# A change to a kernel

A Trainium2 kernel in raw Bass. Each change is traced through the code before it is run; then its result is given, and at the end why.

## The inputs

From the reference program:

~~~python
kernel_name = 'mk_decoder_preln_d2_seqx_r8_6b60b1'
~~~

The reference program's inputs, by name, type and shape:

~~~text
x: float32 [8, 256, 128]
ctx_1024: float32 [8, 256, 128]
L0_attn_Wq: float32 [128, 128]
L0_attn_Wk: float32 [128, 8]
L0_attn_Wv: float32 [128, 8]
L0_attn_Wo: float32 [128, 128]
L0_xattn_Wq: float32 [128, 128]
L0_xattn_bq: float32 [128]
L0_xattn_Wk: float32 [128, 128]
L0_xattn_bk: float32 [128]
L0_xattn_Wv: float32 [128, 128]
L0_xattn_bv: float32 [128]
L0_xattn_Wo: float32 [128, 128]
L0_xattn_bo: float32 [128]
L0_ffn_router_w: float32 [8, 128]
L0_ffn_w1: float32 [8, 512, 128]
L0_ffn_b1: float32 [8, 512]
L0_ffn_w2: float32 [8, 128, 512]
L0_ffn_b2: float32 [8, 128]
L1_attn_in_proj_w: float32 [384, 128]
L1_attn_in_proj_b: float32 [384]
L1_attn_out_proj_w: float32 [128, 256]
L1_attn_out_proj_b: float32 [128]
L1_attn_dyn_w: float32 [240, 128]
L1_attn_dyn_b: float32 [240]
L1_xattn_w_q: float32 [128, 128]
L1_xattn_w_kv: float32 [128, 256]
L1_xattn_w_proj: float32 [128, 128]
L1_xattn_w_rel: float32 [1, 16]
L1_ffn_scale: float32 [128]
L1_ffn_centroids: float32 [8, 128]
L1_ffn_up_w: float32 [8, 128, 512]
L1_ffn_down_w: float32 [8, 256, 128]
~~~

## The kernel

This version passes the check below. Parts that the changes do not touch are left out, as marked.

~~~python
from contextlib import ExitStack, contextmanager
import concourse.bass as bass
from concourse import mybir
F32 = mybir.dt.float32
BF16 = mybir.dt.bfloat16
I32 = mybir.dt.int32
ALU = mybir.AluOpType
ACT = mybir.ActivationFunctionType
AX = mybir.AxisListType
P = 128
B, S, D = 8, 256, 128
H, HD = 16, 8
TILES = B * S // P
HALVES = S // P
# ... lines 15 to 18 left out
QUAD = 4
NQUAD = H // QUAD
SLOTS = 6
ROWS_QK = SLOTS * HD
ROW_REL = ROWS_QK
ROWS_MAX = 96
ROW_M = 96
# ... lines 26 to 31 stand in the diff
    def sem(nm):
        taken.append(nc.alloc_semaphore(f"{name}_{nm}"))
        return taken[-1]
    yield sem
    with nc.Block() as block:
        @block.gpsimd
        def _(pool):
            nc.clear_and_free_semaphores(taken)
def newton_rsqrt(pool, done, base, var, gain, eps, y, t):
    k = 0
    def step(ins):
        nonlocal k
        ins.then_inc(done, 1)
        k += 1
        pool.wait_ge(done, base + k)
    step(pool.tensor_scalar(t[0], var, gain, eps, ALU.mult, ALU.add))
    step(pool.tensor_scalar(y.bitcast(I32), t[0].bitcast(I32), -0.5, RSQRT_SEED, ALU.mult, ALU.add))
    for _ in range(4):
        step(pool.tensor_tensor(t[1], y, y, ALU.mult))
        step(pool.tensor_tensor(t[1], t[1], t[0], ALU.mult))
        step(pool.tensor_scalar(t[1], t[1], -0.5, 1.5, ALU.mult, ALU.add))
# ... lines 53 to 78 stand in the diff
    with ExitStack() as ctx:
        def sb(nm, shape, dt):
            return ctx.enter_context(nc.sbuf_tensor(f"{name}_{nm}", shape, dt))
        def ps(nm, shape):
            return ctx.enter_context(nc.psum_tensor(f"{name}_{nm}", shape, F32))
        sem = ctx.enter_context(phase_semaphores(nc, name))
        bn = sb("bn", [P, HALVES, 6], F32)
        mv = sb("mv", [P, HALVES, 2], F32)
        nt = [sb(f"nt{i}", [P, HALVES], F32) for i in range(2)]
        rstd = sb("rstd", [P, HALVES], F32)
        xn = sb("xn", [P, HALVES, D], F32)
        xnT = [sb(f"xnT{i}", [P, S], F32) for i in range(2)]
# ... lines 91 to 110 stand in the diff
            if lay.get("bq") is not None:
                for k in ("bq", "bk", "bv"):
                    w[k] = sb(f"{k}{i}", [P, 1], F32)
                w["bo"] = sb(f"bo{i}", [P, 1, D], F32)
                w["bvw"] = sb(f"bvw{i}", [P, P], F32)
            W.append(w)
# ... lines 117 to 127 stand in the diff
        s_bvw = sem("s_bvw")
        s_bo_mm = sem("s_bo_mm")
        s_bo = sem("s_bo")
        s_rel = sem("s_rel")
        s_relrows = sem("s_relrows")
# ... lines 133 to 138 left out
        s_xnT = sem("s_xnT")
        s_qk_mm = sem("s_qk_mm")
        s_qk = sem("s_qk")
        s_part = sem("s_part")
        s_parts = sem("s_parts")
        s_spill = sem("s_spill")
        s_load = [sem("s_load0"), sem("s_load1")]
        s_max_mm = sem("s_max_mm")
        s_max = sem("s_max")
        s_negm_mm = sem("s_negm_mm")
        s_mhi = sem("s_mhi")
        s_mlo = sem("s_mlo")
        s_mrows = sem("s_mrows")
        s_v_mm = sem("s_v_mm")
        s_v = sem("s_v")
        s_scores = sem("s_scores")
        s_exp = sem("s_exp")
        s_pv = sem("s_pv")
# ... lines 157 to 159 left out
        s_on = sem("s_on")
        s_ont_mm = sem("s_ont_mm")
        s_onT = sem("s_onT")
        s_out_mm = sem("s_out_mm")
        s_x = sem("s_x")
        STEPS = attention_steps(n)
        n_w = sum(4 + (4 if i in biased else 0) for i in range(len(layers))) + (rel is not None)
        def layer(v):
            return layers[v // B]
        def head_of(v, h):
            return 0 if layer(v)["mqa"] else h
# ... lines 171 to 176 stand in the diff
            return xnT[v % 2][:, :]
        block = ctx.enter_context(nc.Block())
        @block.sync
        def _(sp):
            for lay, w in zip(layers, W):
                for k in ("wq", "wk", "wv", "wo"):
                    sp.dma_start(w[k][:, :], lay[k]).then_inc(s_w, 16)
                if "bq" in w:
                    for k in ("bq", "bk", "bv"):
                        sp.dma_start(w[k][:, :], lay[k]).then_inc(s_w, 16)
# ... lines 187 to 225 stand in the diff
                        sp.wait_ge(s_load[1], loaded(v - 2, 1))
                    for qk, groups in ((0, ((0, 1, 3), (1, 1, 2), (2, 1, 1))), (1, ((0, 3, 1), (0, 2, 1), (0, 1, 1)))):
                        slot = 0
                        for part, many, times in groups:
                            src = parts[:, part:part + many, qk, :]
                            if times > 1:
                                src = parts[:, part:part + 1, qk, :].to_broadcast([P, times, S])
                            m = many * times
# ... lines 234 to 253 stand in the diff
            b1 = B * biased[0] if biased else 0
            for kind, v, k in STEPS:
                if kind == "stat":
                    pool.wait_ge(s_stat, v + 1)
                    if v >= 1:
# ... lines 259 to 265 stand in the diff
                    pool.tensor_tensor(parts[:, 1, :, :], qk32[:, :, :], parts[:, 0, :, :], ALU.subtract).then_inc(s_part, 1)
                    pool.tensor_tensor(r32[:, :, :], qk32[:, :, :], parts[:, 0, :, :], ALU.subtract).then_inc(s_part, 1)
                    pool.wait_ge(s_part, 2 * v + 2)
                    pool.tensor_tensor(parts[:, 2, :, :], r32[:, :, :], parts[:, 1, :, :], ALU.subtract).then_inc(s_parts, 1)
                    if v // B in biased:
                        xt = x_all[:, 2 * (v % B):2 * (v % B) + 2, :]
                        bo = W[v // B]["bo"][:, :, :].to_broadcast([P, HALVES, D])
                        if v == b1:
                            pool.wait_ge(s_bo, 1)
                        pool.wait_ge(s_norm, v + 1)
                        pool.tensor_tensor(xt, xt, bo, ALU.add).then_inc(s_xbias, 1)
        @block.scalar
        def _(act):
            for i in biased:
                act.wait_ge(s_w, 16 * n_w)
# ... lines 281 to 290 stand in the diff
                        act.wait_ge(s_spill, 96 * v)
                    w = W[v // B]
                    if "bq" in w:
# ... lines 294 to 325 stand in the diff
                    if v >= 1:
# ... lines 327 to 346 stand in the diff
                k = 1
                def step(ins):
                    nonlocal k
                    ins.then_inc(s_rel, 1)
                    k += 1
                    dve.wait_ge(s_rel, k)
                step(dve.tensor_scalar(wr[:, :], wr[:, :], 1.0 / SCALE, None, ALU.mult))
                step(dve.tensor_copy(wparts[:, 0, :], wr[:, :]))
# ... lines 355 to 366 stand in the diff
                    if v >= B:
                        dve.wait_ge(s_x, v - B + 1)
                    if v >= 1:
                        dve.wait_ge(s_newton, NEWTON_STEPS * v)
                        dve.wait_ge(s_norm, v)
                    for c in range(HALVES):
                        dve.bn_stats(bn[:, c, :], xt[:, c, :]).then_inc(s_bn, 1)
# ... lines 374 to 377 left out
                elif kind == "norm":
# ... lines 379 to 382 left out
                    for c in range(HALVES):
                        ins = dve.tensor_scalar(xn[:, c, :], xt[:, c, :], mv[:, c, 0:1], rstd[:, c:c + 1],
                                                ALU.subtract, ALU.mult)
                    ins.then_inc(s_norm, 1)
# ... lines 387 to 409 stand in the diff
                        dve.wait_ge(s_ont_mm, v)
# ... lines 411 to 489 stand in the diff
                        pe.wait_ge(s_oT, q // 2)
# ... lines 491 to 523 stand in the diff
CT = TILES // CHUNKS
CN = CT * P
E = 8
class Norm:
    def __init__(self, sb, ps, sem):
# ... lines 529 to 532 left out
        self.xnT = sb("xnT", [P, TILES * P], F32)
# ... lines 534 to 539 left out
        self.s_xnT = sem("s_xnT")
# ... lines 541 to 548 left out
def norm_rstd(pool, n, c, base=0, src=None, gain=1.0, eps=LN_EPS, out=None):
    src = n.mv[:, CT * c:CT * c + CT, 1] if src is None else src
    out = n.rstd[:, CT * c:CT * c + CT] if out is None else out
    newton_rsqrt(pool, n.s_newton, base, src, gain, eps, out, [t[:, :] for t in n.nt])
def norm_turn(pe, n, c, src, ident):
    pe.wait_ge(n.s_norm, c + 1)
    if c >= 2:
        pe.wait_ge(n.s_xnT, c - 1)
    for i in range(CT):
        ins = pe.transpose(n.turnP[c % 2][:, i * P:(i + 1) * P], src(i), ident[:, :])
    ins.then_inc(n.s_turn, 1)
def norm_copy(act, n, c):
    act.wait_ge(n.s_turn, c + 1)
    act.activation(n.xnT[:, c * CN:(c + 1) * CN], n.turnP[c % 2][:, :], ACT.Copy).then_inc(n.s_xnT, 1)
def ffn_phase(nc, name, x_all, ident, gated, experts, router, rms_scale, gate_scratch):
# ... lines 564 to 566 left out
    with ExitStack() as ctx:
        def sb(nm, shape, dt=F32):
            return ctx.enter_context(nc.sbuf_tensor(f"{name}_{nm}", shape, dt))
        def ps(nm, shape):
            return ctx.enter_context(nc.psum_tensor(f"{name}_{nm}", shape, F32))
        sem = ctx.enter_context(phase_semaphores(nc, name))
        n = Norm(sb, ps, sem)
        xn = sb("xn", [P, TILES, D])
# ... lines 575 to 583 left out
        at = sb("at", [P, TILES, 1])
# ... lines 585 to 616 left out
        s_spill = sem("s_spill")
# ... lines 618 to 627 left out
        s_x = sem("s_x")
# ... lines 629 to 632 left out
        def _(sp):
# ... lines 634 to 639 left out
            sp.dma_start(gate_scratch, gT[:, :]).then_inc(s_spill, 16)
            sp.wait_ge(s_spill, 16)
# ... lines 642 to 652 left out
        def _(pool):
# ... lines 654 to 661 left out
            if gated:
# ... lines 663 to 666 left out
                for c in range(CHUNKS):
                    xt = x_all[:, CT * c:CT * c + CT, :]
                    pool.wait_ge(s_xh, c + 1)
                    pool.tensor_tensor(xt, xt, xn[:, CT * c:CT * c + CT, :], ALU.add).then_inc(s_skip, 1)
        @block.scalar
        def _(act):
            if gated:
                for c in range(CHUNKS):
                    act.wait_ge(s_xh, c + 1)
                    for i in range(CT * c, CT * c + CT):
                        if i:
                            act.wait_ge(s_sq, i)
                        act.activation(sq[:, :], xn[:, i, :], ACT.Square, accum_out=ms[:, i:i + 1]).then_inc(s_sq, 1)
# ... lines 680 to 693 left out
            act.activation(gT[:, :], hP[0][:, 0:P], ACT.Copy).then_inc(s_act, 1)
            with act.Fori(0, PAIRS) as i:
                for u in range(U):
# ... lines 697 to 704 left out
                    else:
                        act.wait_ge(s_down, i * U + max(u - 1, 0) + 1)
                        for k in range(n_up):
                            e = u // CHUNKS
                            act.wait_ge(s_up, i * (U * n_up) + u * n_up + k + 1)
                            act.activation(hT[u % 2][:, k, :], hP[k][:, :], ACT.Gelu,
                                           bias=wts[e][:, 1024 + k:1025 + k]).then_inc(s_act, 1)
        @block.vector
        def _(dve):
# ... lines 714 to 721 left out
            if gated:
                dve.wait_ge(s_in, 32)
                for c in range(CHUNKS):
# ... lines 725 to 729 left out
                    for i in range(CT * c, CT * c + CT):
                        ins = dve.scalar_tensor_tensor(out=xs[c % 2][:, i % CT, :], in0=xn[:, i, :], scalar=rms[:, i:i + 1],
# ... lines 732 to 734 left out
            def step(ins):
                nonlocal k
                ins.then_inc(s_route, 1)
                k += 1
                dve.wait_ge(s_route, k)
            full = [P, TILES, E]
            io = iota[:, :, :].to_broadcast(full)
            def first_of(values, extreme, reduce, onehot):
# ... lines 743 to 748 left out
                ins = dve.tensor_tensor(onehot[:, :, :], io, at[:, :, :].to_broadcast(full), ALU.is_equal)
# ... lines 750 to 807 left out
            for c in range(CHUNKS):
# ... lines 809 to 811 left out
                xt = x_all[:, CT * c:CT * c + CT, :]
                dve.tensor_tensor(xt, hP[c][:, :].rearrange("p (t d) -> p t d", d=D), xt, ALU.add).then_inc(s_x, 1)
        @block.tensor
        def _(pe):
            src = (lambda c, i: xs[c % 2][:, i, :]) if gated else (lambda c, i: xn[:, CT * c + i, :])
# ... lines 817 to 879 left out
def across_phase(nc, name, x_all, ident, w_in, b_in, w_dyn, b_dyn, w_out, b_out):
    with ExitStack() as ctx:
        def sb(nm, shape, dt=F32):
            return ctx.enter_context(nc.sbuf_tensor(f"{name}_{nm}", shape, dt))
        def ps(nm, shape):
            return ctx.enter_context(nc.psum_tensor(f"{name}_{nm}", shape, F32))
        sem = ctx.enter_context(phase_semaphores(nc, name))
        n = Norm(sb, ps, sem)
        xn = [sb(f"xn{i}", [P, CT, D]) for i in range(2)]
# ... lines 889 to 910 left out
        outP = ps("outP", [P, D])
# ... lines 912 to 938 left out
        s_x = sem("s_x")
# ... lines 940 to 944 left out
        def _(sp):
# ... lines 946 to 952 left out
        def _(pool):
# ... lines 954 to 972 left out
        def _(act):
# ... lines 974 to 996 left out
        def _(dve):
# ... lines 998 to 1029 left out
            def tap_sum(half):
                dve.wait_ge(s_texp, half + 1)
                flat = trec[half][:, :, :, :].rearrange("p t h o -> p (t h) o")
                dve.tensor_reduce(flat, taps[half][:, :, :], AX.X, ALU.add).then_inc(s_tsum, 1)
                dve.wait_ge(s_tsum, half + 1)
                dve.reciprocal(flat, flat).then_inc(s_taps, 1)
            def scores(half):
                if half:
                    dve.wait_ge(s_weigh, T * half)
                for t in range(T):
# ... lines 1040 to 1045 left out
                    dve.tensor_tensor(product[t % 2][:, :, :], q, qkv[half][:, :, D:2 * D], ALU.mult).then_inc(s_prod, 1)
                    dve.wait_ge(s_prod, m + 1)
                    dve.tensor_reduce(score[:, t, :, :],
                                      product[t % 2][:, :, :].rearrange("p s (h d) -> p s h d", d=HD),
                                      AX.X, ALU.add).then_inc(s_score, 1)
            def softmax(half):
# ... lines 1052 to 1055 left out
                dve.tensor_reduce(astat[:, :, 0, :].rearrange("p t (h o) -> p t h o", o=1), by_source, AX.X, ALU.max).then_inc(s_amax, 1)
# ... lines 1057 to 1062 left out
                dve.tensor_reduce(arec[:, :, :, :], by_source, AX.X, ALU.add).then_inc(s_asum, 1)
                dve.wait_ge(s_asum, half + 1)
                dve.reciprocal(arec[:, :, :, :], arec[:, :, :, :]).then_inc(s_arec, 1)
            def weigh(half):
                for t in range(T):
# ... lines 1068 to 1073 left out
                    dve.tensor_tensor(product[t % 2][:, :, :].rearrange("p s (h d) -> p s h d", d=HD),
                                      qkv[half][:, :, 2 * D:].rearrange("p s (h d) -> p s h d", d=HD),
                                      w.to_broadcast([P, T, H, HD]), ALU.mult).then_inc(s_weigh, 1)
# ... lines 1077 to 1079 left out
            def normalise(half, j):
                g = 2 * half + j
                ts = slice(HT * j, HT * (j + 1))
                for c, (done, src, r, ready, out) in enumerate((
# ... lines 1084 to 1088 left out
                    dve.tensor_tensor(cat[:, ts, c, :].rearrange("p t (h d) -> p t h d", d=HD),
                                      src[:, :, :].rearrange("p t (h d) -> p t h d", d=HD),
                                      r[:, ts, :, :].to_broadcast([P, HT, H, HD]), ALU.mult).then_inc(out, 1)
            def residual(half):
                for t in range(T):
# ... lines 1094 to 1097 left out
                    xt = x_all[:, HALVES * t + half, :]
                    dve.tensor_tensor(xt, outP[:, :], xt, ALU.add).then_inc(s_x, 1)
# ... lines 1100 to 1114 left out
        def _(pe):
# ... lines 1116 to 1118 left out
            pe.wait_ge(n.s_xnT, CHUNKS)
            def into(m):
                half, t = divmod(m, T)
                at = (HALVES * t + half) * P
                if m >= 2:
                    pe.wait_ge(s_qkv, m - 1)
                pe.matmul(inP[m % 2][:, :], n.xnT[:, at:at + P], win[:, :], start=True, stop=True).then_inc(s_in_mm, 1)
            into(0)
            for m in range(HALVES * T):
# ... lines 1128 to 1133 left out
                pe.transpose(turnP[:, 0, :], qkv[half][:, t, 2 * D:], ident[:, :]).then_inc(s_vT_mm, 1)
# ... lines 1135 to 1138 left out
            pe.wait_ge(s_dyn, HALVES * T)
# ... lines 1140 to 1144 left out
            for half in range(HALVES):
# ... lines 1146 to 1152 left out
                for t in range(T):
# ... lines 1154 to 1162 left out
                    if m:
                        pe.wait_ge(s_x, m)
# ... lines 1165 to 1167 left out
def build_decoder(nc, a, out):
    with ExitStack() as ctx:
        def sb(name, shape, dt=F32):
            return ctx.enter_context(nc.sbuf_tensor(name, shape, dt))
        x_all = sb("x_all", [P, TILES, D])
        ident = sb("ident", [P, P])
# ... lines 1174 to 1178 left out
        with ExitStack() as kv:
            ctxT = kv.enter_context(nc.sbuf_tensor("ctxT_sb", [P, B * S], F32))
            with nc.Block() as block:
                @block.sync
                def _(sp):
# ... lines 1184 to 1187 left out
                def _(pool):
                    pool.memset(ident[:, :], 0.0).then_inc(s_ident, 1)
# ... lines 1190 to 1201 left out
        with ExitStack() as kv:
            ctxT = kv.enter_context(nc.sbuf_tensor("ctxT_sb1", [P, B * S], F32))
            with nc.Block() as block:
                @block.sync
                def _(sp):
# ... lines 1207 to 1211 left out
        with nc.Block() as block:
            @block.sync
            def _(sp):
                sp.dma_start(out.rearrange("(t p) d -> p t d", p=P), x_all[:, :, :]).then_inc(s_out, 16)
                sp.wait_ge(s_out, 16)
def kernel(**inputs):
# ... lines 1218 to 1226 left out
    w_kv = i["L1_xattn_w_kv"]
    arrays = {
# ... lines 1229 to 1234 left out
        "cross_bv": i["L0_xattn_bv"].reshape(D, 1), "cross_bo": i["L0_xattn_bo"],
        "router0": i["L0_ffn_router_w"].T,
        "experts0": np.concatenate([i["L0_ffn_w1"].transpose(0, 2, 1), blocks(i["L0_ffn_w2"].transpose(0, 2, 1)),
                                    blocks(i["L0_ffn_b1"][:, :, None]), blocks(i["L0_ffn_b2"][:, :, None])], -1),
        "across_in": i["L1_attn_in_proj_w"].T, "across_in_b": i["L1_attn_in_proj_b"],
# ... lines 1240 to 1246 stand in the diff
    arrays = {k: np.ascontiguousarray(v) for k, v in arrays.items()}
    nc = bacc.Bacc("TRN2", target_bir_lowering=False, num_devices=1)
    aps = {k: nc.dram_tensor(k, v.shape, mybir.dt.from_np(v.dtype), kind="ExternalInput").ap() for k, v in arrays.items()}
    out = nc.dram_tensor("out", (B * S, D), F32, kind="ExternalOutput").ap()
# ... lines 1251 to 1253 left out
~~~

## The check

Each version is built for the chip and then run in the instruction-level simulator with its race detector on. The run must end, and the outputs must be finite and agree with the reference within bounds. A version can fail by a data race, a semaphore race, a deadlock, NaN or inf, wrong values, a read of memory that it has not written, or a refusal by the build. The simulator fills memory that was never written with NaN and refuses most reads of bytes that still belong to an earlier tile.

## Change 1, to the kernel above

~~~diff
--- before.py
+++ after.py
@@ -26,6 +26,9 @@
 ROWS_ALL = 98
 VW = HD + 1
 VCOLS = H * VW + 32
+STACKS = 3
+VBUFS = 4
+SBANKS = 3
 @contextmanager
 def phase_semaphores(nc, name):
     taken = []
@@ -53,26 +56,41 @@
         step(pool.tensor_tensor(y, y, t[1], ALU.mult))
     assert k == NEWTON_STEPS
 NEWTON_STEPS = 18
+SCORES_LAG = 6
+TICK = (
+    (1, "negm", -1, 0), (1, "read_negm", -1, 0), (1, "norm", 2, 0),
+    (2, "pv", -2, 2),
+    (3, "fin", -2, 0), (4, "read_fin", -2, 0),
+    (4, "xnt", 2, 0), (5, "read_xnt", 2, 0),
+    (6, "qk", 2, 0), (7, "load", 1, 0), (7, "read_qk", 2, 0),
+    (7, "pv", -2, 3), (8, "ot", -2, 1),
+    (9, "v", 2, 0), (10, "read_v", 2, 0),
+    (10, "fin", -2, 1), (11, "read_fin", -2, 1),
+    (11, "pv", -1, 0), (12, "stat", 3, 0),
+    (12, "ont", -2, 0), (13, "read_ont", -2, 0),
+    (14, "out", -2, 0), (15, "read_out", -2, 0),
+    (15, "pv", -1, 1), (15, "ot", -1, 0),
+)
 def attention_steps(n):
     out = []
     def add(kind, v, k=0):
         if 0 <= v < n:
             out.append((kind, v, k))
-    add("stat", 0), add("norm", 0), add("xnt", 0), add("qk", 0), add("stat", 1)
+    add("stat", 0)
+    for v in range(2):
+        for kind in ("norm", "xnt", "read_xnt", "qk", "read_qk", "v", "read_v"):
+            add(kind, v)
+        add("stat", v + 1)
+        if v == 0:
+            add("load", 0)
     for t in range(n + 2):
-        head = iter(range(H))
-        def maxima(m):
-            for _ in range(m):
-                add("max", t, next(head))
-        add("scores", t - 1, 0), maxima(2), add("norm", t + 1), add("xnt", t + 1)
-        add("scores", t - 1, 1), add("pv", t - 2, 3), add("ot", t - 2, 1)
-        maxima(2), add("qk", t + 1), maxima(2)
-        add("scores", t - 1, 2), maxima(2), add("fin", t - 2, 0)
-        add("scores", t - 1, 3), add("pv", t - 1, 0), maxima(1), add("fin", t - 2, 1), maxima(2)
-        add("scores", t - 1, 4), maxima(2), add("ont", t - 2)
-        add("scores", t - 1, 5), add("pv", t - 1, 1), add("ot", t - 1, 0), maxima(1), add("out", t - 2), maxima(2)
-        add("scores", t - 1, 6), add("negm", t), add("v", t), add("stat", t + 2)
-        add("scores", t - 1, 7), add("pv", t - 1, 2)
+        for h in range(H):
+            m = H * (t - 1) + h - SCORES_LAG
+            add("scores", m // H, m % H)
+            add("max", t, h)
+            for at, kind, dv, k in TICK:
+                if at == h:
+                    add(kind, t + dv, k)
     return out
 def attention_phase(nc, name, x_all, ident, layers, ctxT, scratch):
     n = B * len(layers)
@@ -91,20 +109,21 @@
         qk32 = sb("qk32", [P, 2, S], F32)
         r32 = sb("r32", [P, 2, S], F32)
         parts = sb("parts", [P, 3, 2, S], BF16)
-        stackQ = [sb(f"stackQ{i}", [ROWS_ALL, H, S], BF16) for i in range(2)]
-        stackK = [sb(f"stackK{i}", [ROWS_ALL, H, S], BF16) for i in range(2)]
-        mx = sb("mx", [P, HALVES, H], F32)
+        stackQ = [sb(f"stackQ{i}", [ROWS_ALL, H, S], BF16) for i in range(STACKS)]
+        stackK = [sb(f"stackK{i}", [ROWS_ALL, H, S], BF16) for i in range(STACKS)]
+        mx = [sb(f"mx{i}", [P, HALVES, H], F32) for i in range(2)]
         mparts = sb("mparts", [H, 2, S], BF16)
-        Vp = [sb(f"Vp{i}", [P, HALVES, VCOLS], F32) for i in range(2)]
+        Vp = [sb(f"Vp{i}", [P, HALVES, VCOLS], F32) for i in range(VBUFS)]
         prob = [sb(f"prob{i}", [P, QUAD, HALVES, S], F32) for i in range(2)]
         oT = [sb(f"oT{i}", [P, 2, S], F32) for i in range(2)]
         rec = sb("rec", [P, HALVES, 8, 1], F32)
         on = sb("on", [P, HALVES, D], F32)
         onT = sb("onT", [P, S], F32)
-        scoresP = [ps(f"scoresP{i}", [P, 2, HALVES, S]) for i in range(2)]
+        scoresP = [ps(f"scoresP{i}", [P, HALVES, S]) for i in range(SBANKS)]
         maxP = [ps(f"maxP{i}", [P, HALVES, S]) for i in range(2)]
         outP = ps("outP", [P, 2, S])
-        misc = ps("misc", [P, 512])
+        miscA = ps("miscA", [P, 512])
+        miscB = ps("miscB", [P, 512])
         W = []
         for i, lay in enumerate(layers):
             w = {k: sb(f"{k}{i}", list(lay[k].shape), F32) for k in ("wq", "wk", "wv", "wo")}
@@ -117,11 +136,11 @@
         biased = [i for i, lay in enumerate(layers) if lay.get("bq") is not None]
         rel = layers[0].get("w_rel")
         if rel is not None:
-            wr = sb("wr", [1, H], F32)
-            wr1 = sb("wr1", [1, H], F32)
-            wparts = sb("wparts", [1, 3, H], BF16)
-            relrow = sb("relrow", [1, 5, H, S], BF16)
-            pos = sb("pos", [1, S], F32)
+            wr = sb("wr", [H, 1], F32)
+            wr1 = sb("wr1", [H, 1], F32)
+            wparts = sb("wparts", [H, 3, 1], BF16)
+            relrow = sb("relrow", [H, 5, S], BF16)
+            pos = sb("pos", [H, S], F32)
         s_w = sem("s_w")
         s_zeros = sem("s_zeros")
         s_ones = sem("s_ones")
@@ -171,6 +190,8 @@
         def loaded(v, half):
             shared = sum(layer(u)["mqa"] for u in range(v + 1))
             return 32 * (v + 1) - (16 * shared if half else 0)
+        def misc_of(k):
+            return miscB if k == 0 else miscA
         def kvT(v):
             if layer(v)["ctx"]:
                 return ctxT[:, (v % B) * S:(v % B + 1) * S]
@@ -187,39 +208,27 @@
                     sp.dma_start(w["bo"][:, 0, :], lay["bo"].partition_broadcast(P)).then_inc(s_w, 16)
             if rel is not None:
                 sp.dma_start(wr[:, :], rel).then_inc(s_w, 16)
-                sp.wait_ge(s_zeros, 4)
-                sp.wait_ge(s_ones, 4)
-                sp.wait_ge(s_rel, 11)
-                for i in range(2):
-                    for c in range(3):
-                        for dst, src in ((stackQ[i], c), (stackK[i], 3)):
-                            sp.dma_start(dst[ROW_REL + c:ROW_REL + c + 1, :, :], relrow[:, src, :, :]).then_inc(s_relrows, 16)
-                        for dst, src in ((stackQ[i], 4), (stackK[i], c)):
-                            sp.dma_start(dst[ROW_REL + 3 + c:ROW_REL + 4 + c, :, :], relrow[:, src, :, :]).then_inc(s_relrows, 16)
-            def load(v, half):
-                if v >= 2:
-                    sp.wait_ge(s_scores, 8 * (v - 2) + (8 if layer(v - 2)["mqa"] else 4 * (half + 1)))
-                if v == 0 and half == 0:
-                    sp.wait_ge(s_zeros, 4)
-                    sp.wait_ge(s_ones, 4)
-                if half == 0:
-                    sp.wait_ge(s_spill, 96 * (v + 1))
-                lo = half * H // 2
-                sp.dma_start(stackQ[v % 2][0:ROWS_QK, lo:lo + H // 2, :],
-                             scratch[v % 2, 0].rearrange("s (d h) q -> (s d) h q", h=H)[:, lo:lo + H // 2, :])\
-                    .then_inc(s_load[half], 16)
-                if layer(v)["mqa"]:
-                    if half == 0:
-                        sp.wait_ge(s_scores, 8 * max(v - 1, 0))
-                        sp.dma_start(stackK[v % 2][0:ROWS_QK, 0:1, :],
-                                     scratch[v % 2, 1].rearrange("s (d h) q -> (s d) h q", h=H)[:, 0:1, :])\
+            def load(v):
+                if v >= STACKS:
+                    sp.wait_ge(s_scores, H * (v - STACKS + 1))
+                else:
+                    sp.wait_ge(s_zeros, 2 * (v + 1))
+                sp.wait_ge(s_spill, 96 * (v + 1))
+                for half in range(2):
+                    lo = half * H // 2
+                    sp.dma_start(stackQ[v % STACKS][0:ROWS_QK, lo:lo + H // 2, :],
+                                 scratch[v % 2, 0].rearrange("s (d h) q -> (s d) h q", h=H)[:, lo:lo + H // 2, :])\
+                        .then_inc(s_load[half], 16)
+                    if layer(v)["mqa"]:
+                        nk = 1 - half
+                    else:
+                        nk = H // 2
+                    if nk:
+                        sp.dma_start(stackK[v % STACKS][0:ROWS_QK, lo:lo + nk, :],
+                                     scratch[v % 2, 1].rearrange("s (d h) q -> (s d) h q", h=H)[:, lo:lo + nk, :])\
                             .then_inc(s_load[half], 16)
-                else:
-                    sp.dma_start(stackK[v % 2][0:ROWS_QK, lo:lo + H // 2, :],
-                                 scratch[v % 2, 1].rearrange("s (d h) q -> (s d) h q", h=H)[:, lo:lo + H // 2, :])\
-                        .then_inc(s_load[half], 16)
             for kind, v, k in STEPS:
-                if kind == "qk":
+                if kind == "read_qk":
                     sp.wait_ge(s_parts, v + 1)
                     if v >= 2:
                         sp.wait_ge(s_load[0], loaded(v - 2, 0))
@@ -234,20 +243,33 @@
                             sp.dma_start(scratch[v % 2, qk, slot:slot + m].rearrange("s p q -> p s q"), src)\
                                 .then_inc(s_spill, 16)
                             slot += m
-                    load(v, 0)
-                elif kind == "negm":
+                elif kind == "load":
+                    load(v)
+                    if v == 0 and rel is not None:
+                        sp.wait_ge(s_rel, 9)
+                        for i in range(STACKS):
+                            sp.wait_ge(s_zeros, 2 * (i + 1))
+                            for dst, many, src, times in ((stackQ[i], 0, 0, 1), (stackK[i], 0, 3, 3),
+                                                          (stackQ[i], 3, 4, 3), (stackK[i], 3, 0, 1)):
+                                at = relrow[:, 0:3, :]
+                                if times > 1:
+                                    at = relrow[:, src:src + 1, :].to_broadcast([H, 3, S])
+                                for c in range(3):
+                                    sp.dma_start(dst[ROW_REL + many + c:ROW_REL + many + c + 1, :, :], at[:, c, :])\
+                                        .then_inc(s_relrows, 16)
+                elif kind == "read_negm":
                     sp.wait_ge(s_mlo, v + 1)
                     for c in range(2):
-                        sp.dma_start(stackQ[v % 2][ROW_M + c:ROW_M + c + 1, :, :], mparts[:, c, :])\
+                        sp.dma_start(stackQ[v % STACKS][ROW_M + c:ROW_M + c + 1, :, :], mparts[:, c, :])\
                             .then_inc(s_mrows, 16)
-                if kind == "negm" and v + 1 < n or kind == "qk" and v == 0:
-                    load(v + 1 if kind == "negm" else 0, 1)
         @block.gpsimd
         def _(pool):
-            for i, t in enumerate((stackK[0][ROW_M:ROWS_ALL, :, :], stackK[1][ROW_M:ROWS_ALL, :, :],
-                                   Vp[0][:, :, :], Vp[1][:, :, :])):
-                pool.memset(t, 1.0).then_inc(s_ones, 1)
-                pool.wait_ge(s_ones, i + 1)
+            for t in Vp:
+                pool.memset(t[:, :, :], 1.0).then_inc(s_ones, 1)
+            pool.wait_ge(s_ones, VBUFS)
+            for t in stackK:
+                pool.memset(t[ROW_M:ROWS_ALL, :, :], 1.0).then_inc(s_ones, 1)
+            pool.wait_ge(s_ones, VBUFS + STACKS)
             if rel is not None:
                 pool.iota(pos[:, :], [[1, S]], base=0, channel_multiplier=0,
                           allow_small_or_imprecise_dtypes=True).then_inc(s_rel, 1)
@@ -259,7 +281,7 @@
                         pool.wait_ge(s_norm, v)
                     newton_rsqrt(pool, s_newton, NEWTON_STEPS * v, mv[:, :, 1], 1.0, LN_EPS, rstd[:, :],
                                  [t[:, :] for t in nt])
-                elif kind == "qk":
+                elif kind == "read_qk":
                     pool.wait_ge(s_qk, v + 1)
                     if v >= 1:
                         pool.wait_ge(s_spill, 96 * v)
@@ -281,10 +303,10 @@
                 act.activation(W[i]["bvw"][:, :], ident[:, :], ACT.Identity, bias=W[i]["bv"][:, 0:1], scale=0.0)\
                     .then_inc(s_bvw, 1)
             for kind, v, k in STEPS:
-                if kind == "xnt":
+                if kind == "read_xnt":
                     act.wait_ge(s_xnT_mm, v + 1)
-                    act.activation(xnT[v % 2][:, :], misc[:, 0:S], ACT.Copy).then_inc(s_xnT, 1)
-                elif kind == "qk":
+                    act.activation(xnT[v % 2][:, :], miscA[:, 0:S], ACT.Copy).then_inc(s_xnT, 1)
+                elif kind == "read_qk":
                     act.wait_ge(s_qk_mm, v + 1)
                     if v >= 1:
                         act.wait_ge(s_parts, v)
@@ -294,32 +316,31 @@
                         if v == B * biased[0]:
                             act.wait_ge(s_w, 16 * n_w)
                         for c, bias in ((0, w["bq"]), (1, w["bk"])):
-                            act.activation(qk32[:, c, :], misc[:, c * S:(c + 1) * S], ACT.Identity, bias=bias[:, 0:1])
-                            ins = act.activation(parts[:, 0, c, :], misc[:, c * S:(c + 1) * S], ACT.Identity, bias=bias[:, 0:1])
+                            act.activation(qk32[:, c, :], miscB[:, c * S:(c + 1) * S], ACT.Identity, bias=bias[:, 0:1])
+                            ins = act.activation(parts[:, 0, c, :], miscB[:, c * S:(c + 1) * S], ACT.Identity, bias=bias[:, 0:1])
                     else:
-                        act.activation(qk32[:, :, :].rearrange("p a b -> p (a b)"), misc[:, :], ACT.Copy)
-                        ins = act.activation(parts[:, 0, :, :].rearrange("p a b -> p (a b)"), misc[:, :], ACT.Copy)
+                        act.activation(qk32[:, :, :].rearrange("p a b -> p (a b)"), miscB[:, :], ACT.Copy)
+                        ins = act.activation(parts[:, 0, :, :].rearrange("p a b -> p (a b)"), miscB[:, :], ACT.Copy)
                     ins.then_inc(s_qk, 1)
-                elif kind == "v":
+                elif kind == "read_v":
                     act.wait_ge(s_v_mm, v + 1)
-                    if v == 0:
-                        act.wait_ge(s_zeros, 4)
-                        act.wait_ge(s_ones, 4)
-                    if v >= 2:
-                        act.wait_ge(s_pv, NQUAD * (v - 1))
+                    if v < VBUFS:
+                        act.wait_ge(s_ones, VBUFS)
+                    else:
+                        act.wait_ge(s_pv, NQUAD * (v - VBUFS + 1))
                     nh = 1 if layer(v)["mqa"] else H
                     act.activation(
-                        Vp[v % 2][:, :, 0:nh * VW].rearrange("p k (h w) -> p k h w", w=VW)[:, :, :, 0:HD],
-                        misc[:, 0:2 * P].rearrange("p (k c) -> p k c", k=2)[:, :, 0:nh * HD].rearrange("p k (h w) -> p k h w", w=HD),
+                        Vp[v % VBUFS][:, :, 0:nh * VW].rearrange("p k (h w) -> p k h w", w=VW)[:, :, :, 0:HD],
+                        miscB[:, 0:2 * P].rearrange("p (k c) -> p k c", k=2)[:, :, 0:nh * HD].rearrange("p k (h w) -> p k h w", w=HD),
                         ACT.Copy).then_inc(s_v, 1)
                 elif kind == "scores":
-                    m = 8 * v + k
+                    m = H * v + k
                     act.wait_ge(s_scores, m + 1)
-                    q = m // 2
-                    if k % 2 == 0 and q >= 2:
+                    q = m // QUAD
+                    if k % QUAD == 0 and q >= 2:
                         act.wait_ge(s_pv, q - 1)
-                    act.activation(prob[q % 2][:, 2 * (m % 2):2 * (m % 2) + 2, :, :].rearrange("p a b c -> p (a b c)"),
-                                   scoresP[m % 2][:, :, :, :].rearrange("p a b c -> p (a b c)"),
+                    act.activation(prob[q % 2][:, m % QUAD, :, :].rearrange("p b c -> p (b c)"),
+                                   scoresP[m % SBANKS][:, :, :].rearrange("p b c -> p (b c)"),
                                    ACT.Exp, scale=SCALE).then_inc(s_exp, 1)
                 elif kind == "ot":
                     act.wait_ge(s_pv, NQUAD * v + 2 * k + 2)
@@ -327,20 +348,20 @@
                         act.wait_ge(s_fin_mm, 2 * (v - 1) + k + 1)
                     act.activation(oT[k][:, :, :].rearrange("p a b -> p (a b)"),
                                    outP[:, :, :].rearrange("p a b -> p (a b)"), ACT.Copy).then_inc(s_oT, 1)
-                elif kind == "ont":
+                elif kind == "read_ont":
                     act.wait_ge(s_ont_mm, v + 1)
                     if v >= 1:
                         act.wait_ge(s_out_mm, v)
-                    act.activation(onT[:, :], misc[:, 0:S], ACT.Copy).then_inc(s_onT, 1)
+                    act.activation(onT[:, :], miscA[:, 0:S], ACT.Copy).then_inc(s_onT, 1)
         @block.vector
         def _(dve):
-            for i in range(2):
+            for i in range(STACKS):
                 for t in (stackQ[i], stackK[i]):
                     dve.memset(t[0:ROW_M, :, :].rearrange("p h q -> p (h q)").bitcast(F32), 0.0).then_inc(s_zeros, 1)
             if biased:
                 w = W[biased[0]]
                 dve.wait_ge(s_bo_mm, 1)
-                dve.tensor_tensor(w["bo"][:, 0, :], misc[:, 0:D], w["bo"][:, 0, :], ALU.add).then_inc(s_bo, 1)
+                dve.tensor_tensor(w["bo"][:, 0, :], miscA[:, 0:D], w["bo"][:, 0, :], ALU.add).then_inc(s_bo, 1)
             if rel is not None:
                 dve.wait_ge(s_w, 16 * n_w)
                 dve.wait_ge(s_rel, 1)
@@ -355,12 +376,9 @@
                 step(dve.tensor_tensor(wr1[:, :], wr[:, :], wparts[:, 0, :], ALU.subtract))
                 step(dve.tensor_copy(wparts[:, 1, :], wr1[:, :]))
                 step(dve.tensor_tensor(wparts[:, 2, :], wr1[:, :], wparts[:, 1, :], ALU.subtract))
-                for c in range(3):
-                    src = wparts[:, c, :].rearrange("p (h o) -> p h o", o=1).to_broadcast([1, H, S])
-                    step(dve.tensor_copy(relrow[:, c, :, :], src))
-                i_row = pos[:, :].rearrange("p (o q) -> p o q", o=1).to_broadcast([1, H, S])
-                step(dve.tensor_scalar(relrow[:, 3, :, :], i_row, -1.0, None, ALU.mult))
-                step(dve.tensor_copy(relrow[:, 4, :, :], i_row))
+                step(dve.tensor_copy(relrow[:, 0:3, :], wparts[:, :, :].to_broadcast([H, 3, S])))
+                step(dve.tensor_scalar(relrow[:, 3, :], pos[:, :], -1.0, None, ALU.mult))
+                step(dve.tensor_copy(relrow[:, 4, :], pos[:, :]))
             for kind, v, k in STEPS:
                 xt = x_all[:, 2 * (v % B):2 * (v % B) + 2, :]
                 if kind == "stat":
@@ -387,23 +405,23 @@
                 elif kind == "max":
                     m = H * v + k
                     dve.wait_ge(s_max_mm, m + 1)
-                    if k == 0 and v >= 1:
-                        dve.wait_ge(s_negm_mm, v)
-                    dve.tensor_reduce(mx[:, :, k:k + 1], maxP[m % 2][:, :, :], AX.X, ALU.max).then_inc(s_max, 1)
-                elif kind == "negm":
+                    if k == 0 and v >= 2:
+                        dve.wait_ge(s_negm_mm, v - 1)
+                    dve.tensor_reduce(mx[v % 2][:, :, k:k + 1], maxP[m % 2][:, :, :], AX.X, ALU.max).then_inc(s_max, 1)
+                elif kind == "read_negm":
                     dve.wait_ge(s_negm_mm, v + 1)
                     if v >= 1:
                         dve.wait_ge(s_mrows, 32 * v)
-                    dve.tensor_scalar(mparts[:, 0, :], misc[0:H, 0:S], -1.0, None, ALU.mult).then_inc(s_mhi, 1)
+                    dve.tensor_scalar(mparts[:, 0, :], miscA[0:H, 0:S], -1.0, None, ALU.mult).then_inc(s_mhi, 1)
                     dve.wait_ge(s_mhi, v + 1)
-                    dve.scalar_tensor_tensor(out=mparts[:, 1, :], in0=misc[0:H, 0:S], scalar=-1.0,
+                    dve.scalar_tensor_tensor(out=mparts[:, 1, :], in0=miscA[0:H, 0:S], scalar=-1.0,
                                              in1=mparts[:, 0, :], op0=ALU.mult, op1=ALU.subtract).then_inc(s_mlo, 1)
-                elif kind == "fin":
+                elif kind == "read_fin":
                     m = 2 * v + k
                     dve.wait_ge(s_fin_mm, m + 1)
                     if m >= 1:
                         dve.wait_ge(s_on, m)
-                    grouped = misc[:, :].rearrange("p (q h c) -> p q h c", q=HALVES, c=32)
+                    grouped = misc_of(k)[:, :].rearrange("p (q h c) -> p q h c", q=HALVES, c=32)
                     dve.reciprocal(rec[:, :, :, :], grouped[:, :, :, HD:HD + 1]).then_inc(s_rec, 1)
                     dve.wait_ge(s_rec, m + 1)
                     if k == 0 and v >= 1:
@@ -411,79 +429,85 @@
                     dve.tensor_tensor(on[:, :, k * 64:(k + 1) * 64].rearrange("p q (h d) -> p q h d", d=HD),
                                       grouped[:, :, :, 0:HD], rec[:, :, :, :].to_broadcast([P, HALVES, 8, HD]),
                                       ALU.mult).then_inc(s_on, 1)
-                elif kind == "out":
+                elif kind == "read_out":
                     dve.wait_ge(s_out_mm, v + 1)
                     if v // B in biased:
                         dve.wait_ge(s_xbias, v - B * biased[0] + 1)
-                    dve.tensor_tensor(xt, misc[:, 0:S].rearrange("p (q d) -> p q d", d=D), xt, ALU.add).then_inc(s_x, 1)
+                    dve.tensor_tensor(xt, miscB[:, 0:S].rearrange("p (q d) -> p q d", d=D), xt, ALU.add).then_inc(s_x, 1)
         @block.tensor
         def _(pe):
             pe.wait_ge(s_w, 16 * n_w)
             if biased:
                 w = W[biased[0]]
                 pe.wait_ge(s_bvw, 1)
-                pe.matmul(misc[:, 0:D], w["bvw"][:, :], w["wo"][:, :], start=True, stop=True).then_inc(s_bo_mm, 1)
+                pe.matmul(miscA[:, 0:D], w["bvw"][:, :], w["wo"][:, :], start=True, stop=True).then_inc(s_bo_mm, 1)
                 pe.wait_ge(s_bo, 1)
-            if rel is not None:
-                pe.wait_ge(s_relrows, 16 * 24)
             for kind, v, k in STEPS:
                 p = v % 2
                 if kind == "xnt":
                     pe.wait_ge(s_norm, v + 1)
-                    if v >= 2:
-                        pe.wait_ge(s_v, v - 1)
-                    elif v == 1:
-                        pe.wait_ge(s_qk, 1)
+                    if v >= 3:
+                        pe.wait_ge(s_mlo, v - 2)
+                    elif v >= 1:
+                        pe.wait_ge(s_xnT, v)
                     for c in range(HALVES):
-                        ins = pe.transpose(misc[:, c * P:(c + 1) * P], xn[:, c, :], ident[:, :])
+                        ins = pe.transpose(miscA[:, c * P:(c + 1) * P], xn[:, c, :], ident[:, :])
                     ins.then_inc(s_xnT_mm, 1)
                 elif kind == "qk":
                     pe.wait_ge(s_xnT, v + 1)
+                    if v >= 4:
+                        pe.wait_ge(s_on, 2 * (v - 4) + 1)
+                    elif v >= 1:
+                        pe.wait_ge(s_v, v)
                     w = W[v // B]
-                    pe.matmul(misc[:, 0:S], w["wq"][:, :], xnT[p][:, :], start=True, stop=True)
-                    pe.matmul(misc[:, S:2 * S], w["wk"][:, :], kvT(v), start=True, stop=True).then_inc(s_qk_mm, 1)
+                    pe.matmul(miscB[:, 0:S], w["wq"][:, :], xnT[v % 2][:, :], start=True, stop=True)
+                    pe.matmul(miscB[:, S:2 * S], w["wk"][:, :], kvT(v), start=True, stop=True).then_inc(s_qk_mm, 1)
+                elif kind == "v":
+                    pe.wait_ge(s_qk, v + 1)
+                    nv = HD if layer(v)["mqa"] else D
+                    for c in range(HALVES):
+                        ins = pe.matmul(miscB[:, c * P:c * P + nv], kvT(v)[:, c * P:(c + 1) * P],
+                                        W[v // B]["wv"][:, :], start=True, stop=True)
+                    ins.then_inc(s_v_mm, 1)
                 elif kind == "max":
                     m = H * v + k
                     if k == 0:
                         pe.wait_ge(s_load[0], loaded(v, 0))
+                        if v == 0 and rel is not None:
+                            pe.wait_ge(s_relrows, 16 * 12 * STACKS)
                     if k == H // 2:
                         pe.wait_ge(s_load[1], loaded(v, 1))
                     if m >= 2:
                         pe.wait_ge(s_max, m - 1)
                     for c in range(HALVES):
-                        ins = pe.matmul(maxP[m % 2][:, c, :], stackQ[p][0:ROWS_MAX, k, c * P:(c + 1) * P],
-                                        stackK[p][0:ROWS_MAX, head_of(v, k), :], start=True, stop=True)
+                        ins = pe.matmul(maxP[m % 2][:, c, :], stackQ[v % STACKS][0:ROWS_MAX, k, c * P:(c + 1) * P],
+                                        stackK[v % STACKS][0:ROWS_MAX, head_of(v, k), :], start=True, stop=True)
                     ins.then_inc(s_max_mm, 1)
                 elif kind == "negm":
                     pe.wait_ge(s_max, H * (v + 1))
-                    pe.wait_ge(s_qk, min(v + 2, n))
                     if v >= 2:
-                        pe.wait_ge(s_x, v - 1)
+                        pe.wait_ge(s_onT, v - 1)
+                    else:
+                        pe.wait_ge(s_xnT, min(v + 3, n))
                     for c in range(HALVES):
-                        ins = pe.transpose(misc[0:H, c * P:(c + 1) * P], mx[:, c, :], ident[:, :])
+                        ins = pe.transpose(miscA[0:H, c * P:(c + 1) * P], mx[v % 2][:, c, :], ident[:, :])
                     ins.then_inc(s_negm_mm, 1)
-                elif kind == "v":
-                    pe.wait_ge(s_mlo, v + 1)
-                    nv = HD if layer(v)["mqa"] else D
-                    for c in range(HALVES):
-                        ins = pe.matmul(misc[:, c * P:c * P + nv], kvT(v)[:, c * P:(c + 1) * P],
-                                        W[v // B]["wv"][:, :], start=True, stop=True)
-                    ins.then_inc(s_v_mm, 1)
                 elif kind == "scores":
-                    m = 8 * v + k
+                    m = H * v + k
                     if k == 0:
                         pe.wait_ge(s_mrows, 32 * (v + 1))
-                    if m >= 2:
-                        pe.wait_ge(s_exp, m - 1)
-                    for a in range(2):
-                        h = 2 * k + a
-                        for c in range(HALVES):
-                            ins = pe.matmul(scoresP[m % 2][:, a, c, :], stackK[p][:, head_of(v, h), c * P:(c + 1) * P],
-                                            stackQ[p][:, h, :], start=True, stop=True)
+                        if v == 0:
+                            pe.wait_ge(s_ones, VBUFS + STACKS)
+                    if m >= SBANKS:
+                        pe.wait_ge(s_exp, m - SBANKS + 1)
+                    for c in range(HALVES):
+                        ins = pe.matmul(scoresP[m % SBANKS][:, c, :],
+                                        stackK[v % STACKS][:, head_of(v, k), c * P:(c + 1) * P],
+                                        stackQ[v % STACKS][:, k, :], start=True, stop=True)
                     ins.then_inc(s_scores, 1)
                 elif kind == "pv":
                     q = NQUAD * v + k
-                    pe.wait_ge(s_exp, 2 * q + 2)
+                    pe.wait_ge(s_exp, QUAD * (q + 1))
                     if k == 0:
                         pe.wait_ge(s_v, v + 1)
                     if k % 2 == 0 and q >= 2:
@@ -491,33 +515,35 @@
                     for c in range(HALVES):
                         for g in range(QUAD):
                             at = VW * head_of(v, QUAD * k + g)
-                            ins = pe.matmul(outP[32 * g:32 * g + 32, k % 2, :], Vp[p][:, c, at:at + 32],
+                            ins = pe.matmul(outP[32 * g:32 * g + 32, k % 2, :], Vp[v % VBUFS][:, c, at:at + 32],
                                             prob[k % 2][:, g, c, :], start=(c == 0), stop=(c == HALVES - 1),
                                             skip_group_check=True)
                     ins.then_inc(s_pv, 1)
                 elif kind == "fin":
                     pe.wait_ge(s_oT, 2 * v + k + 1)
-                    pe.wait_ge(s_qk, min(v + 4, n))
-                    if k == 1:
-                        pe.wait_ge(s_on, 2 * v + 1)
-                    elif v + 1 < n:
-                        pe.wait_ge(s_v, v + 2)
+                    if k == 0:
+                        if v >= 1:
+                            pe.wait_ge(s_x, v)
+                        else:
+                            pe.wait_ge(s_v, min(v + 4, n))
                     else:
-                        pe.wait_ge(s_x, v)
+                        pe.wait_ge(s_xnT, min(v + 5, n))
+                        pe.wait_ge(s_mlo, min(v + 2, n))
                     for c in range(HALVES):
                         for j in range(2):
                             at = (2 * c + j) * P
-                            ins = pe.transpose(misc[:, at:at + P], oT[k][:, j, c * P:(c + 1) * P], ident[:, :])
+                            ins = pe.transpose(misc_of(k)[:, at:at + P], oT[k][:, j, c * P:(c + 1) * P], ident[:, :])
                     ins.then_inc(s_fin_mm, 1)
                 elif kind == "ont":
                     pe.wait_ge(s_on, 2 * v + 2)
                     for c in range(HALVES):
-                        ins = pe.transpose(misc[:, c * P:(c + 1) * P], on[:, c, :], ident[:, :])
+                        ins = pe.transpose(miscA[:, c * P:(c + 1) * P], on[:, c, :], ident[:, :])
                     ins.then_inc(s_ont_mm, 1)
                 elif kind == "out":
                     pe.wait_ge(s_onT, v + 1)
+                    pe.wait_ge(s_v, min(v + 5, n))
                     for c in range(HALVES):
-                        ins = pe.matmul(misc[:, c * D:(c + 1) * D], onT[:, c * P:(c + 1) * P], W[v // B]["wo"][:, :],
+                        ins = pe.matmul(miscB[:, c * D:(c + 1) * D], onT[:, c * P:(c + 1) * P], W[v // B]["wo"][:, :],
                                         start=True, stop=True)
                     ins.then_inc(s_out_mm, 1)
 CHUNKS = 4
@@ -1240,7 +1266,7 @@
         "across_dyn": i["L1_attn_dyn_w"].T, "across_dyn_b": i["L1_attn_dyn_b"],
         "across_out": i["L1_attn_out_proj_w"].T, "across_out_b": i["L1_attn_out_proj_b"],
         "relative_wq": by_dim(i["L1_xattn_w_q"]), "relative_wk": by_dim(w_kv[:, :D]),
-        "relative_wv": w_kv[:, D:], "relative_wo": i["L1_xattn_w_proj"], "relative_w_rel": i["L1_xattn_w_rel"],
+        "relative_wv": w_kv[:, D:], "relative_wo": i["L1_xattn_w_proj"], "relative_w_rel": i["L1_xattn_w_rel"].reshape(H, 1),
         "router1": i["L1_ffn_centroids"].T, "rms_scale": i["L1_ffn_scale"],
         "experts1": np.concatenate([i["L1_ffn_up_w"], blocks(i["L1_ffn_down_w"])], -1),
     }
~~~

### Trace

1. Hunks in diff order:
   - Constants STACKS=3, VBUFS=4, SBANKS=3.
   - SCORES_LAG, the TICK table and a new `attention_steps`, with "read_*" and "load" kinds.
   - Three stackQ/stackK, two mx, four Vp, three one-bank scoresP, and miscA/miscB.
   - Rel tensors move to H partitions.
   - `misc_of` is added.
   - SP gets `load(v)` for both halves, the spill under "read_qk", 36 rel-row DMAs, and mparts rows modulo STACKS.
   - Pool memsets are reordered.
   - ACT and DVE steps that read misc are renamed, and PE steps get new misc waits.
   - `w_rel` is reshaped to (H, 1).

2. PSUM space. scoresP is 2*256*4 = 2048 B, so three banks. maxP takes two, outP one, miscA and miscB two. That is 8 of 8. SBUF: the stacks grow by 16 KiB and Vp by 2816 B. relrow shrinks from 40960 to 2560 B per partition. Nothing comes near the limit.

3. Rel rows. s_rel is 1 from iota, then five steps up to `wparts[:, 2, :]`, then three more, giving 9. `sp.wait_ge(s_rel, 9)` matches. Each stack gets 4*3 DMAs, so `16 * 12 * STACKS` matches. Q rows 48..50 hold the weight parts, K rows 48..50 hold -pos, Q rows 51..53 hold pos, and K rows 51..53 hold the parts, as before. `at[:, c, :]` [H,S] into [1,H,S] has the form of the mparts DMA. iota with multiplier 0 fills all 16 partitions alike. How `rel` is sliced in build_decoder is left out.

4. Initial values. Load v<3 waits `s_zeros` 2(v+1), and the DVE memsets run Q0,K0,Q1,K1,Q2,K2 in strict FIFO. Vp needs s_ones 4, and the K memsets follow only after the pool's own wait for 4. The first scores step waits for 7. Max reads rows 0:96 only, all of them zeroed.

5. Does miscB stay ordered? The tick order is fin0(t-2), qk(t+2), v(t+2), out(t-2).
   - At t=5, fin0(3) waits s_x 3, so out(2) has been read.
   - qk(7) waits s_on 7, which is the fin0(3) read.
   - v(7) waits s_qk 8.
   - out(3) waits s_v 8.
   - At t=2, fin0(0) waits s_v 4, which is v(3), the last user.
   - In the final ticks the min(...,n) bounds fall back on s_x and s_onT.

   Every reader is covered.

6. miscA runs negm(t-1), xnt(t+2), fin1(t-2), ont(t-2).
   - At t=5, negm(4) waits s_onT 3, which is ont(2).
   - xnt(7) waits s_mlo 5.
   - fin1(3) waits s_xnT 8 and s_mlo 5.
   - ont(3) waits s_on 8.
   - For v<2, negm waits s_xnT v+3, and tick v used xnt(v+2).

   `pe.wait_ge(s_xnT, min(v + 3, n))` closes the early case.

7. Scores pipeline.
   - scores(v,k) falls at tick v+1, h=k+6, or tick v+2, h=k-10.
   - pv(v,0) at h=11 follows scores 3 (h=9). pv1 at 15 follows 7 (h=13). pv2 at h=2 follows 11 (h=1). pv3 at h=7 follows 15 (h=5).
   - exp for q=4v+2 needs pv(v,0), issued earlier.
   - Bank m%3 is freed by `s_exp` m-2.
   - ot(v,1) at h=8 comes before pv(v+1,0) at h=11.
   - The last tick, t=n+1, carries scores only for h<6.

   No cycle appears here.

8. Buffer rotation.
   - Vp(v) waits s_pv 4(v-3), so pv(v-4) has ended.
   - mx waits s_negm_mm v-1.
   - Stack v%3 waits s_scores 16(v-2). The last such scores step is at h=5 of tick v-1, and the load is at h=7. No deadlock follows, and the WAR is ordered.

9. Is s_spill ordered? load(v) waits 96(v+1) before SP issues the next read_qk, both in the prologue and in each tick. Only one group of six is in flight. s_mrows: DVE waits 32v before mparts(v), so the pairs never mix.

10. s_load has the same question. SP issues load(0), then spill(1), then at t=0, h=7 load(1). What makes load(0) complete first? The waits in between are s_rel 9 with s_zeros 2, 4 and 6 (or none of these), s_parts 2, s_zeros 4 and s_spill 192. s_parts 2 comes from qk(1), which now sits in the prologue ahead of max(0,0), the first PE wait on s_load[0]. s_rel 9, s_parts 2 and s_zeros do not depend on load(0). If s_spill 192 does not cover load(0) either, `pe.wait_ge(s_load[0], loaded(v, 0))` can be met by load(0)'s increments mixed with load(1)'s.

11. A middle trip, t=5: load(6) is issued at h=7. The s_mlo 5 wait at h=1 follows PE's negm(4), which sits behind max(5,0), so load(5) half 0 is ordered. Half 1 of load(5) is awaited only at max(5,8), h=8, and by SP's own `sp.wait_ge(s_load[1], loaded(v - 2, 1))` for read_qk(7), after load(6) has gone out. The s_scores 80 wait reaches only h=5 work. Unless the s_spill 672 wait covers it, two generations share s_load[1] with a partial threshold, on every such tick.

12. In the earlier code, load(v+1,1) followed negm(v), hence all sixteen max(v) steps, and load(1,0) followed qk(1), which stood behind max(0,0). Those orders are gone. The Trainium skill's "DMA: Bandwidth & Descriptors" says completion is not FIFO per issuing engine and that two in-flight DMAs sharing one semaphore can fill each other's count. The same wait guards the scratch half that spill(v+2) overwrites, and the stack rows that max reads. Data hazards there would follow from a semaphore fault.

13. Weighing. PSUM sharing, rotation, counts and deadlock all close. The open doubt is s_load: from load(1) on, increments of consecutive loads are likely unordered against waits for the earlier one. It stands first at max(0,0). The values would probably come out right in simulated time, so a pass remains possible if the detector treats the SP queue as ordered. The forecast is a semaphore race.

Verdict before the run: it fails with a semaphore race (chance of passing: 41 in 100).

### Result

The version passed the check.

## Why change 1 passed

A near version failed with a data race:

~~~text
RaceCondition: Serialization hazard (Pool instruction with Q7 core 6 writing SBUF partitions 96-111 then Pool instruction with Q7 core 0 writing SBUF partitions 96-111): the earlier instruction is Pool instruction #11 and engine Pool is only synchronized with Pool instructions through #7 when the current instruction issues; two Q7 cores both reading, or both writing, the same 16 SBUF partitions at the same time can corrupt data and hang the Pool engine (seen on trn2 hardware). Make the Pool engine wait for the earlier instruction's completion before it issues the current one.
Earlier instruction:
[cut]
~~~

From that version to this one:

~~~diff
--- before.py
+++ after.py
@@ -59,6 +59,6 @@
 SCORES_LAG = 6
 TICK = (
-    (0, "pv", -2, 2),
     (1, "negm", -1, 0), (1, "read_negm", -1, 0), (1, "norm", 2, 0),
+    (2, "pv", -2, 2),
     (3, "fin", -2, 0), (4, "read_fin", -2, 0),
     (4, "xnt", 2, 0), (5, "read_xnt", 2, 0),
@@ -267,6 +267,8 @@
             for t in Vp:
                 pool.memset(t[:, :, :], 1.0).then_inc(s_ones, 1)
+            pool.wait_ge(s_ones, VBUFS)
             for t in stackK:
                 pool.memset(t[ROW_M:ROWS_ALL, :, :], 1.0).then_inc(s_ones, 1)
+            pool.wait_ge(s_ones, VBUFS + STACKS)
             if rel is not None:
                 pool.iota(pos[:, :], [[1, S]], base=0, channel_multiplier=0,
~~~

The easiest place to break was the Pool start-up. Each `Vp` memset starts at partition 0, so core 6 writes partitions 96 to 111. `stackK[...][ROW_M:ROWS_ALL]` starts at 96, and cores are counted from the operand's start, so core 0 writes there. Different cores then write one group of 16 partitions, and Pool program order does not order them. The message states this rule.

`pool.wait_ge(s_ones, VBUFS)` completes all four `Vp` memsets first. The near version lacks it, and its message names core 6 then core 0 on 96-111. The pair is likely the last `Vp` memset (#11) and the first `stackK` memset. `pool.wait_ge(s_ones, VBUFS + STACKS)` likewise protects the later full-partition Pool work.

The schedule had a second risk. `pv(v,2)` waits for `s_exp` 16v+12, so `scores(v,11)` must precede it on PE. That score step is issued at h=1, and `(2, "pv", -2, 2)` follows it. At h=0, where the near version has it, PE would wait for its own later work; that version's message reports only the Pool race, so no output shows this deadlock.

The `s_load` waits were accepted by the checker, likely because each `load(v)` first waits for `s_spill` 96(v+1), which counts DMAs that SP issued after `load(v-1)` on the same queue. No output shows this reason, and the pass settles nothing about the chip.

The trace in hindsight. Steps 10 to 13 went wrong as a forecast. They found that `load(6)` can be issued before half 1 of `load(5)` is awaited on `s_load`, but left open whether it is covered by the `s_spill` wait before it, which counts spill(6), which SP issued after `load(5)`; for `load(1)` it counts spill(1), issued after `load(0)`. They then took the skill page's non-FIFO completion rule to leave consecutive loads unordered, although step 13 admitted the alternative. The printed code cannot show which rule the checker uses.

Step 11 misstated a number: `sp.wait_ge(s_scores, H * (v - STACKS + 1))` gives 64 for v=6, not 80. Step 8 had the correct formula.

Step 4 mentioned the Pool's wait for 4 but never asked which cores write partitions 96 to 111, so the near version's hazard went unexamined. Step 7 checked the `pv2` placement correctly.

To carry over. When Pool memsets with different start partitions follow one another, map each operand's cores from its own start and look for a completion wait between them. When two in-flight DMAs share a semaphore, keep the chip risk apart from what the checker may accept.
